# A change to a kernel

A Trainium2 kernel in raw Bass. Each change is traced through the code before it is run; then its result is given, and at the end why.

## The inputs

From the reference program:

~~~python
kernel_name = 'mk_adj_preln_d2_adj_256_10ca76'
~~~

The reference program's inputs, by name, type and shape:

~~~text
x: float32 [8, 2048, 256]
adj: int32 [2048, 2048]
L0_gnn_Wq: float32 [256, 256]
L0_gnn_bq: float32 [256]
L0_gnn_Wk: float32 [256, 256]
L0_gnn_bk: float32 [256]
L0_gnn_Wv: float32 [256, 256]
L0_gnn_bv: float32 [256]
L0_gnn_Wo: float32 [256, 256]
L0_gnn_bo: float32 [256]
L0_gnn_gamma: float32 [256]
L0_gnn_beta: float32 [256]
L1_gnn_W: float32 [4, 256, 64]
L1_gnn_a: float32 [4, 128]
~~~

## The kernel

This version passes the check below. Parts that the changes do not touch are left out, as marked.

~~~python
from contextlib import ExitStack
import concourse.bass as bass
from concourse import mybir
ALU = mybir.AluOpType
ACT = mybir.ActivationFunctionType
AX = mybir.AxisListType
F32 = mybir.dt.float32
F32R = mybir.dt.float32r
BF16 = mybir.dt.bfloat16
I32 = mybir.dt.int32
I8 = mybir.dt.int8
F8 = mybir.dt.float8e4
P = 128
F = 256
FH = F // P
N = 2048
NB = 8
H = 4
D = F // H
PAIRS = H // 2
BLK = N // P
TW = 512
T = N // TW
TB = TW // P
CHUNK = 256
KPC = CHUNK // P
CH = N // CHUNK
# ... lines 28 to 32 left out
SPC = PAIRS * KPC
STEPS = CH * SPC
HALF = STEPS // 2
CPH = CH // 2
BSTEPS = T * STEPS
GPH = CPH * PAIRS
NCONST = 10
LAG = 2
ES = 6
NS = GPH + 3
# ... lines 43 to 56 stand in the diff
    link(ins)
    dve.memset(eps_var, 0.0)
    for j in range(n):
        ins = dve.bn_aggr(mv[:, j, :], stats[:, j, :])
    link(ins)
def ln_rsqrt(dve, link, part, y, a, eps_var, mv):
    if part == 0:
        link(dve.tensor_scalar(eps_var, mv[:, :, 1], EPS, None, ALU.add))
        link(dve.tensor_scalar(y.bitcast(I32), eps_var.bitcast(I32), -0.5, MAGIC, ALU.mult, ALU.add))
    else:
        link(dve.scalar_tensor_tensor(out=a, in0=y, scalar=-0.5, in1=y, op0=ALU.mult, op1=ALU.mult))
        link(dve.tensor_tensor(a, a, eps_var, ALU.mult))
        link(dve.scalar_tensor_tensor(out=y, in0=a, scalar=1.5, in1=y, op0=ALU.add, op1=ALU.mult))
def linker(dve, chain, before, part=None):
    count = [0 if part is None else 2 + (2 + 3 * (part - 1) if part else 0)]
    def link(ins):
        count[0] += 1
        ins.then_inc(chain, 1)
        dve.wait_ge(chain, before + count[0])
    return link
def layer0(nc, mask, x, adjT, wqT, wkT, wvT, woT, bq, bk, bv, bo, gamma, beta, x1, nb):
    with ExitStack() as ctx:
        def sb(name, shape, dt=F32):
            return ctx.enter_context(nc.sbuf_tensor(name, shape, dt))
        def ps(name, shape, dt=F32):
# ... lines 82 to 88 stand in the diff
        ident = sb("ident", [P, P])
# ... lines 90 to 106 stand in the diff
        r_s = sb("r_s", [P, TW], F32R)
        ctxT = sb("ctxT", [P, PAIRS, TW])
        xr = sb("xr", [P, TB, F])
        hy = sb("hy", [P, TB, F])
# ... lines 111 to 116 left out
        psS = ps("psS", [P, 2, 2, TW])
        psN = ps("psN", [P, PAIRS, TW])
        psD = ps("psD", [P, TW])
        psM = ps("psM", [P, TW])
        const_in = sem("const_in")
        adj_in = [sem(f"adj_in{i}") for i in range(2)]
        mask_done = [sem(f"mask_done{i}") for i in range(2)]
# ... lines 124 to 146 stand in the diff
        num_done = sem("num_done")
        numcopy_done = sem("numcopy_done")
        sums_done = sem("sums_done")
        sums_read = sem("sums_read")
# ... lines 151 to 153 left out
        bcast_done = sem("bcast_done")
# ... lines 155 to 158 left out
        hr_done = sem("hr_done")
        hb_done = sem("hb_done")
        y_done = sem("y_done")
        yn_done = sem("yn_done")
        affine_chain = sem("affine_chain")
# ... lines 164 to 173 stand in the diff
        HALVES = 2 * T
        GROUPS = HALVES * GPH
        SUMS = T * (2 * GPH - PAIRS)
        def sums_until(half, i):
# ... lines 178 to 180 left out
        def place(s):
            return s % STEPS // SPC * KPC + s % KPC, s // KPC % PAIRS
        def chunk_sums_until(s):
            return s // SPC * KPC + s % KPC + 1
        def later_stage(s):
            half = s // HALF - 1
            tile, st = divmod(s - HALF, STEPS)
            if s >= BSTEPS + HALF - EARLY:
# ... lines 189 to 206 stand in the diff
                        sp.wait_ge(mask_done[k], t)
                    sp.dma_start(stage[k], adj_v[:, 8 * k:8 * k + 8, t * TW:(t + 1) * TW]).then_inc(adj_in[k], 16)
            def load_residual(b, t):
                sp.wait_ge(x1_out, b * (16 * T) + 16 * t + 16)
                sp.dma_start(xr[:, :, :], tile_of(x_v, b, t)).then_inc(xr_in, 16)
            def store(b, t):
                sp.wait_ge(o_done, b * T + t + 1)
# ... lines 214 to 241 stand in the diff
                for b in range(nb - 1):
                    batch(b, False)
            batch(nb - 1, True)
            sp.wait_ge(x1_out, nb * T * 16 + 16)
        @block.gpsimd
        def _(pool):
# ... lines 248 to 253 left out
            chain(pool.memset(ident[:, :], 0.0))
            pool.affine_select(out=ident[:, :], in_=ident[:, :], compare_op=ALU.not_equal, fill=1.0,
# ... lines 256 to 280 left out
            pool.wait_ge(const_in, 16 * NCONST)
            def step(b, s):
                half, ss, t, st = later_stage(s)
                i = ss - PICK_AT
                if half is not None and 0 <= i < GPH:
                    pair, slot = i % PAIRS, (half * GPH + i) % NS
                    if half % 2 == 0 and i < 2 * PAIRS:
                        if i >= PAIRS:
                            pool.wait_ge(norm_done, b * GROUPS + half * GPH + i + 1)
                            if half >= 2:
                                pool.wait_ge(oproj_done, b * (2 * T) + half)
                            pool.tensor_tensor(ctxT[:, pair, :], num[:, (slot - PAIRS) % NS, :], num[:, slot, :],
                                               ALU.add).then_inc(ctx_done, 1)
                    else:
                        pool.wait_ge(norm_done, b * GROUPS + half * GPH + i + 1)
                        before = (half, i - PAIRS) if i >= PAIRS else (half - 1, GPH + i - PAIRS)
                        pool.wait_ge(ctx_done, b * SUMS + sums_until(*before))
                        pool.tensor_tensor(ctxT[:, pair, :], ctxT[:, pair, :], num[:, slot, :], ALU.add)                            .then_inc(ctx_done, 1)
                if half is not None and half % 2 == 1 and ss == RES_AT + 2:
                    pool.wait_ge(hr_done, b * T + half // 2 + 1)
                    pool.tensor_tensor(hy[:, :, :], hy[:, :, :], b_o[:, None, :].to_broadcast([P, TB, F]),
                                       ALU.add).then_inc(hb_done, 1)
                if t is not None and st == LN_AT + 6:
                    pool.wait_ge(yn_done, b * T + t + 1)
                    pool.tensor_tensor(hy[:, :, :], hy[:, :, :], g_row[:, None, :].to_broadcast([P, TB, F]),
                                       ALU.mult).then_inc(affine_chain, 1)
                    pool.wait_ge(affine_chain, b * (2 * T) + 2 * t + 1)
                    pool.wait_ge(xr_in, b * (16 * T) + 16 * t + 16)
                    pool.tensor_tensor(hy[:, :, :], hy[:, :, :], xr[:, :, :], ALU.add).then_inc(affine_chain, 1)
                    pool.wait_ge(affine_chain, b * (2 * T) + 2 * t + 2)
# ... lines 311 to 365 stand in the diff
                    g = s // 2 - LAG
                    act.wait_ge(num_done, b * GROUPS + g + 1)
                    if g >= NS:
                        act.wait_ge(ctx_done, b * SUMS + sums_until((g - NS) // GPH, (g - NS) % GPH))
                    act.activation(num[:, g % NS, :], psN[:, g % PAIRS, :], ACT.Copy).then_inc(numcopy_done, 1)
                if half is not None and ss == SUMS_AT:
                    act.wait_ge(sums_done, b * (BSTEPS // 2) + (half + 1) * CPH * KPC)
                    if half >= 1:
                        act.wait_ge(r_done, b * HALVES + half)
                    act.activation(r_f[:, :], psD[:, :], ACT.Copy).then_inc(sums_read, 1)
                if half is not None and ss == SPLIT_AT:
                    act.wait_ge(inv_done, b * HALVES + half + 1)
                    if half >= 1:
                        act.wait_ge(bcast_done, b * GROUPS + half * GPH)
                    act.activation(r_s[:, :], r_f[:, :], ACT.Copy).then_inc(inv_hi_done, 1)
                if s < BSTEPS:
                    act.wait_ge(clip_done, b * BSTEPS + s + 1)
                    act.activation(e_sb[:, s % ES], e_sb[:, s % ES], ACT.Exp, scale=SCALE).then_inc(exp_done, 1)
                if half is not None and half % 2 == 1 and ss == RES_AT:
                    t = half // 2
# ... lines 386 to 475 stand in the diff
                if half is not None and 0 <= i < GPH:
                    slot = (half * GPH + i) % NS
                    dve.wait_ge(bcast_done, b * GROUPS + half * GPH + i + 1)
                    dve.wait_ge(numcopy_done, b * GROUPS + half * GPH + i + 1)
                    dve.tensor_tensor(num[:, slot, :], num[:, slot, :], psM[:, :], ALU.mult).then_inc(norm_done, 1)
            def step(b, s):
                half, ss, t, st = later_stage(s)
                if s % 2 == 0:
                    normalize(b, s)
                if t is not None and st in (PROJ_AT + 1, PROJ_AT + 3):
                    j = (st - PROJ_AT) // 2
                    dve.wait_ge(oproj_done, b * (2 * T) + 2 * t + j + 1)
                    dve.wait_ge(hb_done, b * T + t + 1)
                    dve.tensor_tensor(hy[:, 2 * j:2 * j + 2, :], psM[:, :].rearrange("p (a f) -> p a f", a=2),
                                      hy[:, 2 * j:2 * j + 2, :], ALU.add).then_inc(y_done, 1)
                if s < BSTEPS:
                    kb, _ = place(s)
                    cols = slice(s // STEPS * TW, (s // STEPS + 1) * TW)
                    if s >= ES:
                        dve.wait_ge(sums_done, b * (BSTEPS // 2) + chunk_sums_until(s - ES))
                    dve.wait_ge(scores_done, b * BSTEPS + s + 1)
                    dve.scalar_tensor_tensor(
                        out=e_sb[:, s % ES], in0=psS[:, s % 2], scalar=-CLIP_RAW,
                        in1=mask[:, kb, cols][:, None, :].to_broadcast([P, 2, TW]),
                        op0=ALU.max, op1=ALU.min).then_inc(clip_done, 1)
                if s % 2 == 1:
                    normalize(b, s)
                if half is not None and INV_AT <= ss < INV_AT + TB:
                    cols = slice((ss - INV_AT) * P, (ss - INV_AT + 1) * P)
                    if ss == INV_AT:
                        dve.wait_ge(sums_read, b * HALVES + half + 1)
                    ins = dve.reciprocal(r_f[:, cols], r_f[:, cols])
                    if ss == INV_AT + TB - 1:
                        ins.then_inc(inv_done, 1)
                if half is not None and ss == SPLIT_AT:
                    dve.wait_ge(inv_hi_done, b * HALVES + half + 1)
                    dve.scalar_tensor_tensor(out=r_s[:, :], in0=r_s[:, :].bitcast(F32), scalar=lo_rows[:, 0:1],
                                             in1=r_f[:, :], op0=ALU.mult, op1=ALU.add).then_inc(r_done, 1)
                if t is not None and LN_AT <= st < LN_AT + 6:
                    n = b * T + t
                    if st == LN_AT:
                        dve.wait_ge(y_done, 2 * n + 2)
                        ln_moments(dve, linker(dve, ln2_chain, n * LN), mv2, st2, var2[:, :], lambda j: hy[:, j, :], TB)
                    elif st < LN_AT + 5:
                        part = st - LN_AT - 1
                        ln_rsqrt(dve, linker(dve, ln2_chain, n * LN, part), part, rs2[:, :], tmp2[:, :], var2[:, :], mv2)
                    else:
                        for j in range(TB):
# ... lines 524 to 617 stand in the diff
                    return
                (kb, pair), g = place(u), u // KPC
                pe.wait_ge(exp_done, b * BSTEPS + u + 1)
                if u % KPC == 0 and g >= PAIRS:
                    pe.wait_ge(numcopy_done, b * GROUPS + g - 1)
                for i in range(2):
                    hd = 2 * pair + i
                    ins = pe.matmul(psN[64 * i:64 * i + 64, pair, :], v_sb[:, kb, hd * D:(hd + 1) * D],
                                    e_sb[:, u % ES, i, :], start=u % KPC == 0, stop=u % KPC == KPC - 1,
                                    skip_group_check=True)
                if u % KPC == KPC - 1:
                    ins.then_inc(num_done, 1)
            def denominators(b, u):
                if not 0 <= u < BSTEPS or place(u)[1] != PAIRS - 1:
                    return
                c = u // SPC % CPH
                first, last = u % HALF == KPC, u % HALF == HALF - 1
                if first and u >= HALF:
                    pe.wait_ge(sums_read, b * HALVES + u // HALF)
                for hd in range(H):
                    slot = (u - KPC * (PAIRS - 1 - hd // 2)) % ES
                    ins = pe.matmul(psD[32 * hd:32 * hd + 32, :], hot[:, c, :],
                                    e_sb[:, slot, hd % 2, :], start=first, stop=last,
                                    skip_group_check=True)
                ins.then_inc(sums_done, 1)
            def broadcast(b, s):
                half, ss, _, _ = later_stage(s)
                i = ss - PICK_AT
                if half is not None and 0 <= i < GPH:
                    n = half * GPH + i
                    if i == 0:
# ... lines 649 to 655 stand in the diff
                    j = (st - PROJ_AT) // 2
                    if j == 0:
                        pe.wait_ge(ctx_done, b * SUMS + sums_until(2 * t + 1, GPH - 1))
                    else:
                        pe.wait_ge(y_done, b * (2 * T) + 2 * t + 1)
                    for a in range(2):
                        col = (2 * j + a) * P
                        for pair in range(PAIRS):
                            ins = pe.matmul(psM[:, a * F:(a + 1) * F], ctxT[:, pair, col:col + P],
# ... lines 665 to 693 stand in the diff
KC = 4
KCH = BLK // KC
TT = 2
TH = T // TT
SW = TT * TW
# ... lines 699 to 706 left out
SIGN_LEAD = 10
# ... lines 708 to 721 left out
def layer1(nc, mask, x1, w, a1, a2, out, nb):
    with ExitStack() as ctx:
        def sb(name, shape, dt=F32):
            return ctx.enter_context(nc.sbuf_tensor(name, shape, dt))
        def ps(name, shape, dt=F32):
            return ctx.enter_context(nc.psum_tensor(name, shape, dt))
        def sem(name):
            return ctx.enter_context(nc.semaphore(name))
# ... lines 730 to 735 left out
        ident = sb("ident1", [P, P])
        xin = sb("xin1", [P, 2, TB, F])
        stats = sb("stats1", [P, TB, 6])
        mv = sb("mv1", [P, BLK, 2])
        var = sb("var1", [P, BLK])
        rs = sb("rs1", [P, BLK])
        tmp = sb("tmp1", [P, BLK])
        hT = sb("hT1", [P, FH, TW])
# ... lines 744 to 768 left out
        const_in = sem("const1_in")
# ... lines 770 to 774 left out
        x_in = [sem(f"x1_in{i}") for i in range(2)]
        ln_chain = sem("ln1_chain")
        h_done = sem("h1_done")
        tr_done = sem("tr1_done")
        hT_done = sem("hT1_done")
# ... lines 780 to 791 left out
        q_done = sem("q_done")
# ... lines 793 to 814 left out
        x_v = x1.rearrange("b (t j p) f -> b t p j f", p=P, j=TB)
        out_v = out.rearrange("b (t j p) f -> b t p j f", p=P, j=TB)
        def tile_of(v, b, t):
            return v[b:b + 1, t:t + 1].rearrange("o q p j f -> (o q p) j f")
# ... lines 819 to 832 left out
        def _(sp):
            def load_x(b, t):
                n = b * T + t
                if n >= 2:
                    sp.wait_ge(tr_done, n - 1)
                sp.dma_start(xin[:, t % 2], tile_of(x_v, b, t)).then_inc(x_in[t % 2], 16)
            def exchange_max(b):
                sp.wait_ge(mxp_done, b + 1)
# ... lines 841 to 860 left out
            def store(b, t):
                sp.wait_ge(fin_done, b * T + t + 1)
                sp.dma_start(tile_of(out_v, b, t), o_sb[:, TB * t:TB * t + TB, :]).then_inc(out_done[t], 16)
# ... lines 864 to 886 left out
        def _(pool):
            def mix(UN):
                b, u = divmod(UN, U)
                hd, t = divmod(u, T)
                r, blocks = red[:, UN % 2], slice(TB * t, TB * t + TB)
# ... lines 892 to 899 left out
            def divide(UN):
                b, u = divmod(UN, U)
                hd, t = divmod(u, T)
                r, blocks = red[:, UN % 2], slice(TB * t, TB * t + TB)
# ... lines 904 to 908 left out
            def finish(b, t):
                rows = slice(TB * t, TB * t + TB)
# ... lines 911 to 940 left out
        def _(act):
            def signs(n, part):
# ... lines 943 to 951 left out
                for k in (2 * part, 2 * part + 1):
                    ins = act.activation(ring_s[:, n % RING, k, :], eiB[:, V % 2, :], ACT.Sign,
                                         bias=ejb[:, b % 2, KC * c + k, hd:hd + 1])
# ... lines 955 to 963 left out
            for g in range(FIRST, LAST):
                n, part = divmod(g + SIGN_LEAD, 2)
# ... lines 966 to 1004 left out
        def _(dve):
# ... lines 1006 to 1041 left out
            def edge_terms(b):
# ... lines 1043 to 1046 left out
                rows = rs[:, :, None].to_broadcast([P, BLK, H])
# ... lines 1048 to 1119 left out
        def _(pe):
            def work(g):
# ... lines 1122 to 1128 left out
                for j in range(TB):
# ... lines 1130 to 1132 left out
                    for k in range(KC):
                        kb = KC * c + k
# ... lines 1135 to 1145 left out
            for g in range(FIRST, LAST):
# ... lines 1147 to 1160 left out
                for i in range(2):
                    for b, t in tile_at(g, WH_AT1[i]):
# ... lines 1163 to 1167 left out
                        for k in range(2):
                            nodes = slice((2 * i + k) * P, (2 * i + k + 1) * P)
# ... lines 1170 to 1180 left out
def build(nc, x, adjT, wqT, wkT, wvT, woT, bq, bk, bv, bo, gamma, beta, w, a1, a2, out):
    x1 = nc.dram_tensor("x_between", [NB, N, F], F32).ap()
# ... lines 1183 to 1208 left out
~~~

## The check

Each version is built for the chip and then run in the instruction-level simulator with its race detector on. The run must end, and the outputs must be finite and agree with the reference within bounds. A version can fail by a data race, a semaphore race, a deadlock, NaN or inf, wrong values, a read of memory that it has not written, or a refusal by the build. The simulator fills memory that was never written with NaN and refuses most reads of bytes that still belong to an earlier tile.

## Change 1, to the kernel above

~~~diff
--- before.py
+++ after.py
@@ -43,14 +43,13 @@
 LN = 13
 SUMS_AT, INV_AT, SPLIT_AT, PICK_AT, RES_AT = 2, 2, 6, 8, 8
 PROJ_AT, LN_AT = 2, 6
-QUERY_AT = (6, 9)
 EARLY = 2
 TAIL = HALF + LN_AT + 7 - EARLY
-STATS_AT = (-32, -16, 6, 11)
-H_AT = (-27, -11, 11, 16)
-TR_AT = (2, 7, 12, 17)
-Q_AT = 13
+STATS_AT = (-32, -25, -18, -11)
+H_AT = (-27, -20, -13, -6)
+K_AT = (1, 5, 9, 13)
 MASK_AT = 5
+GAP = 18
 def ln_moments(dve, link, mv, stats, eps_var, rows, n):
     for j in range(n):
         ins = dve.bn_stats(stats[:, j, :], rows(j))
@@ -82,7 +81,7 @@
             return ctx.enter_context(nc.psum_tensor(name, shape, dt))
         def sem(name):
             return ctx.enter_context(nc.semaphore(name))
-        w_s = sb("w_s", [P, 2, 3 * FH, F], F32R)
+        w_s = sb("w_s", [P, 3 * FH, F])
         w_o = sb("w_o", [P, FH, F])
         b_q, b_k = sb("b_q", [P, PAIRS]), sb("b_k", [P, PAIRS])
         b_v, b_o, g_row, be_row = (sb(n, [P, F]) for n in ("b_v", "b_o", "g_row", "be_row"))
@@ -90,17 +89,17 @@
         hot = sb("hot", [P, CPH, 32])
         lo_rows = sb("lo_rows", [P, 1])
         pick = sb("pick", [P, GPH, P], F32R)
-        xin = sb("xin", [P, 2, TB, F])
+        xin = sb("xin", [P, T, TB, F])
+        hT = sb("hT", [P, 2, FH, TW])
         qT = sb("qT", [P, PAIRS, N])
-        kS = sb("kS", [P, H, N], F32R)
+        kT = sb("kT", [P, PAIRS, N])
         v_sb = sb("v_sb", [P, BLK, F])
         stats = sb("stats", [P, TB, 6])
         mv = sb("mv", [P, TB, 2])
         var = sb("var", [P, TB])
-        rs = sb("rs", [P, BLK])
-        nmr = sb("nmr", [P, BLK])
+        rs = sb("rs", [P, 2, BLK])
+        nmr = sb("nmr", [P, 2, BLK])
         tmp = sb("tmp", [P, TB])
-        qM = sb("qM", [P, 2, 2, H, TW], F32R)
         e_sb = sb("e_sb", [P, ES, 2, TW])
         num = sb("num", [P, NS, TW])
         r_f = sb("r_f", [P, TW])
@@ -124,23 +123,18 @@
         ident_done = sem("ident_done")
         consts_done = sem("consts_done")
         pool_chain = sem("pool_chain")
-        x_in = [sem(f"x_in{i}") for i in range(2)]
+        x_in = [sem(f"x_in{i}") for i in range(T)]
         ln_chain, ln2_chain = sem("ln_chain"), sem("ln2_chain")
         stats_done = sem("stats_done")
         h_done = sem("h_done")
         tr_done = sem("tr_done")
-        w_hi_done, w_lo_done = sem("w_hi_done"), sem("w_lo_done")
-        hT_hi_done, hT_lo_done = sem("hT_hi_done"), sem("hT_lo_done")
-        qT_done = sem("qT_done")
+        hT_done = [sem(f"hT_done{c}") for c in range(FH)]
         kproj_done = sem("kproj_done")
-        khi_done = sem("khi_done")
-        klo_done = sem("klo_done")
+        k_done = sem("k_done")
         vproj_done = sem("vproj_done")
         v_done = sem("v_done")
         qproj_done = sem("qproj_done")
-        qhi_done = sem("qhi_done")
-        qlo_once = sem("qlo_once")
-        qlo_done = sem("qlo_done")
+        q_done = sem("q_done")
         scores_done = sem("scores_done")
         clip_done = sem("clip_done")
         exp_done = sem("exp_done")
@@ -164,10 +158,6 @@
         o_done = sem("o_done")
         x1_out = sem("x1_out")
         stage = [e_sb[:, 0:4, :, :].rearrange("p s a w -> p (s a) w").bitcast(I32), num[:, 0:8, :].bitcast(I32)]
-        w_f = v_sb[:, 0:3 * FH, :]
-        def hT(t, part, c=None):
-            halves = qM[:, 1, part, FH * (t % 2):FH * (t % 2) + FH, :]
-            return halves if c is None else halves[:, c, :]
         adj_v = adjT.rearrange("(k p) n -> p k n", p=P)
         x_v = x.rearrange("b (t j p) f -> b t p j f", p=P, j=TB)
         x1_v = x1.rearrange("b (t j p) f -> b t p j f", p=P, j=TB)
@@ -189,18 +179,19 @@
                 tile, st = T, s - (BSTEPS + HALF - EARLY)
             return (half if 0 <= half < HALVES else None, s % HALF,
                     tile - 1 if 1 <= tile <= T else None, st)
-        def next_query(s):
-            t = s // STEPS + 1
-            return (t if t < T and s % STEPS < HALF else None), s % STEPS
+        def turned(t):
+            return psN if t else psS[:, 0]
+        def turned_at(t):
+            return K_AT[t - 1] + 1 if t else 0
         def tile_of(v, b, t):
             return v[bass.ds(b, 1), t:t + 1].rearrange("o q p j f -> (o q p) j f")
         block = ctx.enter_context(nc.Block())
         @block.sync
         def _(sp):
-            def load_x(b, t, first=False):
-                if not (first and t < 2):
-                    sp.wait_ge(tr_done, b * T + t - 1)
-                sp.dma_start(xin[:, t % 2], tile_of(x_v, b, t)).then_inc(x_in[t % 2], 16)
+            def load_x(b, t):
+                if b:
+                    sp.wait_ge(tr_done, (b - 1) * T + t + 1)
+                sp.dma_start(xin[:, t], tile_of(x_v, b, t)).then_inc(x_in[t], 16)
             def load_adjacency(t):
                 for k in range(2):
                     if t >= 1:
@@ -214,28 +205,23 @@
                 sp.dma_start(tile_of(x1_v, b, t), hy[:, :, :]).then_inc(x1_out, 16)
             def batch(b, last):
                 if not last:
-                    load_x(b + 1, 0)
-                    load_x(b + 1, 1)
-                for t in range(T - 1):
+                    for t in range(T):
+                        load_x(b + 1, t)
+                for t in range(T):
                     load_residual(b, t)
                     store(b, t)
-                load_residual(b, T - 1)
-                if not last:
-                    load_x(b + 1, 2)
-                    load_x(b + 1, 3)
-                store(b, T - 1)
-            load_x(0, 0, True)
-            load_x(0, 1, True)
-            for dst, src in ((w_f[:, 0:2], wkT), (w_f[:, 2:4], wvT), (w_f[:, 4:6], wqT), (w_o[:, :, :], woT)):
+            load_x(0, 0)
+            load_x(0, 1)
+            for dst, src in ((w_s[:, 0:2], wkT), (w_s[:, 2:4], wvT), (w_s[:, 4:6], wqT), (w_o[:, :, :], woT)):
                 sp.dma_start(dst, src.rearrange("(c p) n -> p c n", p=P)).then_inc(const_in, 16)
             sp.dma_start(b_q[:, :], bq).then_inc(const_in, 16)
             sp.dma_start(b_k[:, :], bk).then_inc(const_in, 16)
             for dst, src in ((b_v, bv), (b_o, bo), (g_row, gamma), (be_row, beta)):
                 sp.dma_start(dst[:, :], src.partition_broadcast(P)).then_inc(const_in, 16)
             load_adjacency(0)
-            load_x(0, 2, True)
+            load_x(0, 2)
+            load_x(0, 3)
             load_adjacency(1)
-            load_x(0, 3, True)
             load_adjacency(2)
             load_adjacency(3)
             if nb > 1:
@@ -311,55 +297,30 @@
                     pool.tensor_tensor(hy[:, :, :], hy[:, :, :], be_row[:, None, :].to_broadcast([P, TB, F]),
                                        ALU.add).then_inc(o_done, 1)
             for b in range(nb):
-                for s in range(HALF, BSTEPS + TAIL):
-                    step(b, s)
+                for s in range(BSTEPS + (GAP if b + 1 < nb else TAIL)):
+                    if s >= HALF:
+                        step(b, s)
+                    if b and s < TAIL - GAP:
+                        step(b - 1, BSTEPS + GAP + s)
         @block.scalar
         def _(act):
-            def q_high(b, t, pair):
-                act.wait_ge(qT_done, b * (T * PAIRS) + t * PAIRS + pair + 1)
-                for i in range(2):
-                    rows = slice(64 * i, 64 * i + 64)
-                    for j in range(2):
-                        ins = act.activation(qM[64 * j:64 * j + 64, t % 2, 0, 2 * pair + i, :],
-                                             qT[rows, pair, t * TW:(t + 1) * TW], ACT.Copy)
-                ins.then_inc(qhi_done, 1)
-            def q_low_twice(b, t, pair):
-                act.wait_ge(qlo_once, b * (T * PAIRS) + t * PAIRS + pair + 1)
-                for i in range(2):
-                    rows, other = slice(64 * i, 64 * i + 64), slice(64 - 64 * i, 128 - 64 * i)
-                    hd = 2 * pair + i
-                    ins = act.activation(qM[other, t % 2, 1, hd, :], qM[rows, t % 2, 1, hd, :].bitcast(F32), ACT.Copy)
-                ins.then_inc(qlo_done, 1)
             def prepare(b, v):
                 for t in range(T):
                     if v == H_AT[t]:
                         act.wait_ge(stats_done, b * T + t + 1)
                         for j in range(TB):
                             n = TB * t + j
-                            ins = act.activation(xin[:, t % 2, j, :], xin[:, t % 2, j, :], ACT.Relu,
-                                                 bias=nmr[:, n:n + 1], scale=rs[:, n:n + 1])
+                            ins = act.activation(xin[:, t, j, :], xin[:, t, j, :], ACT.Relu,
+                                                 bias=nmr[:, b % 2, n:n + 1], scale=rs[:, b % 2, n:n + 1])
                         ins.then_inc(h_done, 1)
-                    if v == TR_AT[t] + 1:
+                    if v == turned_at(t):
                         act.wait_ge(tr_done, b * T + t + 1)
-                        act.activation(hT(t, 0), psS[:, 0, :, :], ACT.Copy).then_inc(hT_hi_done, 1)
-                    pair = v - TR_AT[t] - 2
-                    if 0 <= pair < PAIRS:
-                        act.wait_ge(kproj_done, b * (T * PAIRS) + t * PAIRS + pair + 1)
-                        for i in range(2):
-                            rows = slice(64 * i, 64 * i + 64)
-                            ins = act.activation(kS[rows, 2 * pair + i, t * TW:(t + 1) * TW],
-                                                 psS[rows, 1, pair, :], ACT.Identity,
-                                                 bias=b_k[rows, pair:pair + 1])
-                        ins.then_inc(khi_done, 1)
-                    pair = v - TR_AT[t] - 3
-                    if 0 <= pair < PAIRS:
-                        act.wait_ge(qproj_done, b * (T * PAIRS) + t * PAIRS + pair + 1)
-                        act.activation(qT[:, pair, t * TW:(t + 1) * TW], psS[:, 0, pair, :], ACT.Identity,
-                                       bias=b_q[:, pair:pair + 1]).then_inc(qT_done, 1)
-                if 0 <= v - Q_AT < PAIRS:
-                    q_high(b, 0, v - Q_AT)
-                if 0 <= v - Q_AT - 3 < PAIRS:
-                    q_low_twice(b, 0, v - Q_AT - 3)
+                        act.activation(hT[:, t % 2, 0, :], turned(t)[:, 0, :], ACT.Copy).then_inc(hT_done[0], 1)
+                    if v == K_AT[t] + 1:
+                        for pair in range(PAIRS):
+                            act.wait_ge(kproj_done, b * (T * PAIRS) + t * PAIRS + pair + 1)
+                            act.activation(kT[:, pair, t * TW:(t + 1) * TW], psS[:, 1, pair, :], ACT.Identity,
+                                           bias=b_k[:, pair:pair + 1]).then_inc(k_done, 1)
             def step(b, s):
                 half, ss, _, _ = later_stage(s)
                 if s >= 2 * LAG and s % 2 == 0 and s < BSTEPS + 2 * LAG:
@@ -386,90 +347,59 @@
                     act.wait_ge(xr_in, b * (16 * T) + 16 * t + 16)
                     for j in range(TB):
                         n = TB * t + j
-                        ins = act.activation(hy[:, j, :], xr[:, j, :], ACT.Relu, bias=nmr[:, n:n + 1],
-                                             scale=rs[:, n:n + 1])
+                        ins = act.activation(hy[:, j, :], xr[:, j, :], ACT.Relu, bias=nmr[:, b % 2, n:n + 1],
+                                             scale=rs[:, b % 2, n:n + 1])
                     ins.then_inc(hr_done, 1)
-                t, st = next_query(s)
-                if t is not None and st - 1 in QUERY_AT:
-                    q_high(b, t, QUERY_AT.index(st - 1))
-                if t is not None and st - 4 in QUERY_AT:
-                    q_low_twice(b, t, QUERY_AT.index(st - 4))
             for v in range(-STEPS, TAIL):
-                if v == TR_AT[0]:
+                if v == K_AT[0]:
                     act.wait_ge(const_in, 16 * NCONST)
-                    act.activation(w_s[:, 0], w_f, ACT.Copy).then_inc(w_hi_done, 1)
                 prepare(0, v)
-                if v - MASK_AT in TR_AT:
-                    t = TR_AT.index(v - MASK_AT)
+                if v - MASK_AT in K_AT:
+                    t = K_AT.index(v - MASK_AT)
                     act.wait_ge(adj_in[1], 16 * (t + 1))
                     act.activation(mask[:, 8:16, t * TW:(t + 1) * TW], stage[1], ACT.Copy,
                                    bias=-CLIP_RAW, scale=2 * CLIP_RAW).then_inc(mask_done[1], 1)
             act.wait_ge(mask_done[0], T)
             act.wait_ge(mask_done[1], T)
-            if nb > 1:
-                for b in range(nb - 1):
-                    for s in range(BSTEPS + TAIL):
-                        step(b, s)
+            for b in range(nb):
+                for s in range(BSTEPS + (GAP if b + 1 < nb else TAIL)):
+                    step(b, s)
+                    if b and s < TAIL - GAP:
+                        step(b - 1, BSTEPS + GAP + s)
+                    if b + 1 < nb:
                         prepare(b + 1, s - BSTEPS)
-            for s in range(BSTEPS + TAIL):
-                step(nb - 1, s)
         @block.vector
         def _(dve):
-            def q_low(b, t, pair, i):
-                if i == 0:
-                    dve.wait_ge(qhi_done, b * (T * PAIRS) + t * PAIRS + pair + 1)
-                rows = slice(64 * i, 64 * i + 64)
-                hd = 2 * pair + i
-                ins = dve.scalar_tensor_tensor(
-                    out=qM[rows, t % 2, 1, hd, :], in0=qT[rows, pair, t * TW:(t + 1) * TW],
-                    scalar=0.0, in1=qM[rows, t % 2, 0, hd, :].bitcast(F32), op0=ALU.add, op1=ALU.subtract)
-                if i == 1:
-                    ins.then_inc(qlo_once, 1)
-            def prepare(b, v, first):
+            def prepare(b, v):
                 for t in range(T):
                     blocks = slice(TB * t, TB * t + TB)
                     if v == STATS_AT[t]:
-                        dve.wait_ge(x_in[t % 2], b * (8 * T) + 16 * (t // 2) + 16)
+                        dve.wait_ge(x_in[t], 16 * (b + 1))
                         ln_moments(dve, linker(dve, ln_chain, (b * T + t) * LN), mv, stats, var[:, :],
-                                   lambda j: xin[:, t % 2, j, :], TB)
+                                   lambda j: xin[:, t, j, :], TB)
                     part = v - STATS_AT[t] - 1
                     if 0 <= part < 4:
-                        if part == 0 and t == T - 1 and not first:
-                            dve.wait_ge(hr_done, b * T)
-                        ln_rsqrt(dve, linker(dve, ln_chain, (b * T + t) * LN, part), part, rs[:, blocks], tmp[:, :],
-                                 var[:, :], mv)
+                        ln_rsqrt(dve, linker(dve, ln_chain, (b * T + t) * LN, part), part, rs[:, b % 2, blocks],
+                                 tmp[:, :], var[:, :], mv)
                     if part == 3:
-                        dve.scalar_tensor_tensor(out=nmr[:, blocks], in0=mv[:, :, 0], scalar=-1.0, in1=rs[:, blocks],
-                                                 op0=ALU.mult, op1=ALU.mult).then_inc(stats_done, 1)
-                    if v == TR_AT[t] + 1:
-                        dve.wait_ge(hT_hi_done, b * T + t + 1)
-                        dve.scalar_tensor_tensor(out=hT(t, 1), in0=psS[:, 0, :, :], scalar=0.0,
-                                                 in1=hT(t, 0).bitcast(F32), op0=ALU.add, op1=ALU.subtract)\
-                           .then_inc(hT_lo_done, 1)
-                    pair = v - TR_AT[t] - 2
-                    if 0 <= pair < PAIRS:
-                        dve.wait_ge(khi_done, b * (T * PAIRS) + t * PAIRS + pair + 1)
-                        for i in range(2):
-                            rows = slice(64 * i, 64 * i + 64)
-                            other = slice(64 - 64 * i, 128 - 64 * i)
-                            cols = slice(t * TW, (t + 1) * TW)
-                            ins = dve.scalar_tensor_tensor(
-                                out=kS[other, 2 * pair + i, cols], in0=psS[rows, 1, pair, :],
-                                scalar=b_k[rows, pair:pair + 1],
-                                in1=kS[rows, 2 * pair + i, cols].bitcast(F32),
-                                op0=ALU.add, op1=ALU.subtract)
-                        ins.then_inc(klo_done, 1)
-                    j = v - TR_AT[t] - 4
+                        dve.scalar_tensor_tensor(out=nmr[:, b % 2, blocks], in0=mv[:, :, 0], scalar=-1.0,
+                                                 in1=rs[:, b % 2, blocks], op0=ALU.mult, op1=ALU.mult)\
+                           .then_inc(stats_done, 1)
+                    if v == turned_at(t):
+                        dve.wait_ge(tr_done, b * T + t + 1)
+                        dve.tensor_copy(hT[:, t % 2, 1, :], turned(t)[:, 1, :]).then_inc(hT_done[1], 1)
+                    if v == K_AT[t] + 2:
+                        for pair in range(PAIRS):
+                            dve.wait_ge(qproj_done, b * (T * PAIRS) + t * PAIRS + pair + 1)
+                            dve.tensor_scalar(qT[:, pair, t * TW:(t + 1) * TW], psS[:, 0, pair, :],
+                                              b_q[:, pair:pair + 1], None, ALU.add).then_inc(q_done, 1)
+                    j = v - K_AT[t] - 3
                     if 0 <= j < TB // 2:
                         n = TB * t + 2 * j
                         dve.wait_ge(vproj_done, b * (BLK // 2) + n // 2 + 1)
                         dve.tensor_tensor(v_sb[:, n:n + 2, :],
-                                          psN[:, j, :].rearrange("p (a f) -> p a f", a=2),
+                                          psS[:, 1, j, :].rearrange("p (a f) -> p a f", a=2),
                                           b_v[:, None, :].to_broadcast([P, 2, F]), ALU.add).then_inc(v_done, 1)
-                pair = v - Q_AT - 1
-                if 0 <= pair < PAIRS:
-                    for i in range(2):
-                        q_low(b, 0, pair, i)
             def normalize(b, s):
                 half, ss, _, _ = later_stage(s)
                 i = ss - PICK_AT
@@ -524,94 +454,85 @@
                             ins = dve.tensor_scalar(hy[:, j, :], hy[:, j, :], mv2[:, j, 0:1], rs2[:, j:j + 1],
                                                     ALU.subtract, ALU.mult)
                         ins.then_inc(yn_done, 1)
-                t, st = next_query(s)
-                for pair in range(PAIRS):
-                    for i in range(2):
-                        if t is not None and st == QUERY_AT[pair] + 2 + i:
-                            q_low(b, t, pair, i)
             for v in range(-STEPS, TAIL):
-                if v == TR_AT[0]:
-                    dve.wait_ge(w_hi_done, 1)
-                    dve.scalar_tensor_tensor(out=w_s[:, 1], in0=w_f, scalar=0.0, in1=w_s[:, 0].bitcast(F32),
-                                             op0=ALU.add, op1=ALU.subtract).then_inc(w_lo_done, 1)
-                prepare(0, v, True)
-                if v - MASK_AT in TR_AT:
-                    t = TR_AT.index(v - MASK_AT)
+                if v == K_AT[0]:
+                    dve.wait_ge(const_in, 16 * NCONST)
+                prepare(0, v)
+                if v - MASK_AT in K_AT:
+                    t = K_AT.index(v - MASK_AT)
                     dve.wait_ge(adj_in[0], 16 * (t + 1))
                     dve.tensor_scalar(mask[:, 0:8, t * TW:(t + 1) * TW], stage[0], 2 * CLIP_RAW, -CLIP_RAW,
                                       ALU.mult, ALU.add).then_inc(mask_done[0], 1)
             dve.wait_ge(consts_done, 1)
             dve.wait_ge(mask_done[0], T)
             dve.wait_ge(mask_done[1], T)
-            if nb > 1:
-                for b in range(nb - 1):
-                    for s in range(BSTEPS + TAIL):
-                        step(b, s)
-                        prepare(b + 1, s - BSTEPS, False)
-            for s in range(BSTEPS + TAIL):
-                step(nb - 1, s)
+            for b in range(nb):
+                for s in range(BSTEPS + (GAP if b + 1 < nb else TAIL)):
+                    step(b, s)
+                    if b and s < TAIL - GAP:
+                        step(b - 1, BSTEPS + GAP + s)
+                    if b + 1 < nb:
+                        prepare(b + 1, s - BSTEPS)
         @block.tensor
         def _(pe):
             def product(out, left, right):
-                terms = [(c, i, j) for c in range(FH) for i in range(2) for j in range(2)]
-                for n, (c, i, j) in enumerate(terms):
-                    ins = pe.matmul(out, left(i, c), right(j, c), start=n == 0, stop=n == len(terms) - 1)
+                for c in range(FH):
+                    ins = pe.matmul(out, left(c), right(c), start=c == 0, stop=c == FH - 1)
                 return ins
+            def turn(b, t, first):
+                pe.wait_ge(h_done, b * T + t + 1)
+                if t == 0 and not first:
+                    pe.wait_ge(clip_done, b * BSTEPS - 1)
+                if t == 1 and not first:
+                    pe.wait_ge(numcopy_done, b * GROUPS)
+                for c in range(FH):
+                    for j in range(TB):
+                        ins = pe.transpose(turned(t)[:, c, j * P:(j + 1) * P], xin[:, t, j, c * P:(c + 1) * P], ident[:, :])
+                ins.then_inc(tr_done, 1)
             def prepare(b, v, first):
+                n = b * (T * PAIRS)
                 for t in range(T):
-                    cols = slice(t * TW, (t + 1) * TW)
-                    if v == TR_AT[t]:
-                        pe.wait_ge(h_done, b * T + t + 1)
-                        if t:
-                            pe.wait_ge(qT_done, b * (T * PAIRS) + t * PAIRS)
-                        elif not first:
+                    if v == K_AT[t]:
+                        for c in range(FH):
+                            pe.wait_ge(hT_done[c], b * T + t + 1)
+                        if t == 0 and not first:
                             pe.wait_ge(clip_done, b * BSTEPS)
-                        for c in range(FH):
-                            for j in range(TB):
-                                ins = pe.transpose(psS[:, 0, c, j * P:(j + 1) * P],
-                                                   xin[:, t % 2, j, c * P:(c + 1) * P], ident[:, :])
-                        ins.then_inc(tr_done, 1)
-                    pair = v - TR_AT[t] - 1
-                    if 0 <= pair < PAIRS:
-                        if pair == 0:
-                            pe.wait_ge(hT_lo_done, b * T + t + 1)
-                        if t:
-                            pe.wait_ge(klo_done, b * (T * PAIRS) + (t - 1) * PAIRS + pair + 1)
-                        product(psS[:, 1, pair, :], lambda i, c: w_s[:, i, c, pair * P:(pair + 1) * P],
-                                lambda i, c: hT(t, i, c)).then_inc(kproj_done, 1)
-                    pair = v - TR_AT[t] - 2
-                    if 0 <= pair < PAIRS:
-                        product(psS[:, 0, pair, :], lambda i, c: w_s[:, i, 2 * FH + c, pair * P:(pair + 1) * P],
-                                lambda i, c: hT(t, i, c)).then_inc(qproj_done, 1)
-                    j = v - TR_AT[t] - 3
+                        for pair in range(PAIRS):
+                            if t:
+                                pe.wait_ge(v_done, n + (t - 1) * PAIRS + pair + 1)
+                            product(psS[:, 1, pair, :], lambda c: w_s[:, c, pair * P:(pair + 1) * P],
+                                    lambda c: hT[:, t % 2, c, :]).then_inc(kproj_done, 1)
+                        if t + 1 < T:
+                            turn(b, t + 1, first)
+                    if v == K_AT[t] + 1:
+                        for pair in range(PAIRS):
+                            if t:
+                                pe.wait_ge(q_done, n + (t - 1) * PAIRS + pair + 1)
+                            product(psS[:, 0, pair, :], lambda c: w_s[:, 2 * FH + c, pair * P:(pair + 1) * P],
+                                    lambda c: hT[:, t % 2, c, :]).then_inc(qproj_done, 1)
+                    j = v - K_AT[t] - 2
                     if 0 <= j < TB // 2:
-                        n = TB * t + 2 * j
-                        if t:
-                            pe.wait_ge(v_done, b * (BLK // 2) + n // 2 - 1)
-                        elif not first:
-                            pe.wait_ge(numcopy_done, b * GROUPS)
+                        pe.wait_ge(k_done, n + t * PAIRS + j + 1)
                         for a in range(2):
                             nodes = slice((2 * j + a) * P, (2 * j + a + 1) * P)
-                            ins = product(psN[:, j, a * F:(a + 1) * F], lambda i, c: hT(t, i, c)[:, nodes],
-                                          lambda i, c: w_s[:, i, FH + c, :])
+                            ins = product(psS[:, 1, j, a * F:(a + 1) * F], lambda c: hT[:, t % 2, c, nodes],
+                                          lambda c: w_s[:, FH + c, :])
                         ins.then_inc(vproj_done, 1)
-                if v == TAIL - 1:
-                    pe.wait_ge(qT_done, b * (T * PAIRS) + T * PAIRS)
-                    pe.wait_ge(klo_done, b * (T * PAIRS) + T * PAIRS)
-                    pe.wait_ge(v_done, b * (BLK // 2) + BLK // 2)
             def scores(b, s):
                 if s >= BSTEPS:
                     return
                 t, (kb, pair) = s // STEPS, place(s)
                 if s >= 2:
                     pe.wait_ge(clip_done, b * BSTEPS + s - 1)
-                if s % STEPS in (0, KPC):
-                    pe.wait_ge(qlo_done, b * (T * PAIRS) + t * PAIRS + pair + 1)
+                if s == 0:
+                    pe.wait_ge(k_done, (b + 1) * (T * PAIRS))
+                    pe.wait_ge(q_done, (b + 1) * (T * PAIRS))
+                if s == 1:
+                    pe.wait_ge(v_done, (b + 1) * (BLK // 2))
                 for i in range(2):
-                    hd = 2 * pair + i
-                    for part in range(2):
-                        ins = pe.matmul(psS[:, s % 2, i, :], kS[:, hd, kb * P:(kb + 1) * P],
-                                        qM[:, t % 2, part, hd, :], start=part == 0, stop=part == 1)
+                    rows = slice(64 * i, 64 * i + 64)
+                    ins = pe.matmul(psS[:, s % 2, i, :], kT[rows, pair, kb * P:(kb + 1) * P],
+                                    qT[rows, pair, t * TW:(t + 1) * TW], start=True, stop=True)
                 ins.then_inc(scores_done, 1)
             def numerators(b, u):
                 if not 0 <= u < BSTEPS:
@@ -649,7 +570,8 @@
                         pe.wait_ge(r_done, b * HALVES + half + 1)
                     else:
                         pe.wait_ge(norm_done, b * GROUPS + n)
-                    pe.matmul(psM[:, :], pick[:, i, :], r_s[:, :], start=True, stop=True).then_inc(bcast_done, 1)
+                    rows = slice(64 * (i % PAIRS), 64 * (i % PAIRS) + 64)
+                    pe.matmul(psM[:, :], pick[rows, i, :], r_s[rows, :], start=True, stop=True).then_inc(bcast_done, 1)
             def project(b, s):
                 _, _, t, st = later_stage(s)
                 if t is not None and st in (PROJ_AT, PROJ_AT + 2):
@@ -665,29 +587,36 @@
                                             w_o[:, pair, :], start=pair == 0, stop=pair == PAIRS - 1)
                     ins.then_inc(oproj_done, 1)
             def step(b, s):
+                if s > BSTEPS:
+                    project(b, s)
+                    broadcast(b, s)
+                    return
                 if s % 2:
                     return
+                if s == BSTEPS and b + 1 < nb:
+                    turn(b + 1, 0, False)
                 project(b, s)
                 broadcast(b, s)
                 scores(b, s)
                 scores(b, s + 1)
-                broadcast(b, s + 1)
+                if s < BSTEPS:
+                    broadcast(b, s + 1)
                 for of in (numerators, denominators):
                     of(b, s - LAG)
                     of(b, s + 1 - LAG)
             pe.wait_ge(ident_done, 1)
-            for v in range(TAIL):
-                if v == TR_AT[0] + 1:
-                    pe.wait_ge(w_lo_done, 1)
+            turn(0, 0, True)
+            pe.wait_ge(const_in, 16 * NCONST)
+            for v in range(GAP):
                 prepare(0, v, True)
             pe.wait_ge(consts_done, 1)
-            if nb > 1:
-                for b in range(nb - 1):
-                    for s in range(BSTEPS + TAIL):
-                        step(b, s)
+            for b in range(nb):
+                for s in range(BSTEPS + (GAP if b + 1 < nb else TAIL)):
+                    step(b, s)
+                    if b and s < TAIL - GAP:
+                        step(b - 1, BSTEPS + GAP + s)
+                    if b + 1 < nb:
                         prepare(b + 1, s - BSTEPS, False)
-            for s in range(BSTEPS + TAIL):
-                step(nb - 1, s)
 W1 = D + 2
 XW = D + 1
 PARTS = 3
~~~

### Trace

1. Hunks in order.
- Constants: STATS_AT, H_AT, K_AT=(1,5,9,13), GAP=18; QUERY_AT, TR_AT, Q_AT go.
- Buffers: w_s becomes F32 [P,6,F]; xin has T slots; new hT [P,2,2,512]; kT replaces kS; qM goes; rs and nmr get a batch-parity axis.
- Semaphores: x_in per tile, hT_done per half c, k_done, q_done; the hi/lo set goes.
- Helpers: `turned(t)` is psS[:,0] for t=0, else psN; `turned_at` gives 0,2,6,10.
- sync: load order and waits. gpsimd, scalar, vector, tensor: batch b-1's steps 146..154 interleave with steps 0..8 of b.
- PE: single products, `turn`, half-array scores (rows 64*i), half-array `pick[rows, i, :]`, step order after s=128.

2. Numbers: T=4, STEPS=32, HALF=16, BSTEPS=128, GPH=8, GROUPS=64, NS=11, TAIL=27. Space: w_s -6 KiB, xin +8, hT +8, kS to kT -16, qM -32 per partition, so SBUF shrinks.

3. LN front end. Does xin get overwritten early? `sp.wait_ge(tr_done, (b - 1) * T + t + 1)` holds the load until that tile's transposes have completed, and they follow ACT's Relu (h_done) and DVE's statistics. x_in[t] reaches 16(b+1), one load per batch in flight. Each tile's chain makes 2+2+9=13=LN increments, and the slots -32..-28, -25..-21, -18..-14, -11..-7 do not overlap. Closed.

4. rs/nmr parity. Batch b+1 writes the half last used by b-1, whose last Relu is at RES_AT, half 7, s=136. The wait on hr_done was removed. The order remains: Pool waits hr_done and posts hb_done; DVE waits `hb_done` at s=145 of b-1, before s=97 of b. Ordered through that line.

5. Can the first transpose of a new batch hit live scores? `turn(b + 1, 0, False)` at s=128 waits clip_done b*128-1 (b the new batch): clips 0..126 done, and psS[:,0] was last read by clip 126. psS[:,1] is written at v=1 after clip_done b*128. Ordered.

6. psN as transpose target, t=1, issued on PE at v=1 (s=129), waits numcopy_done b*64. Is there a cycle with ACT? ACT copies g=s//2-2 for s<132, so g=63 comes at s=130. It needs num_done 64, posted by PE at s=128. In the same ACT iteration, after the copy, prepare v=2 waits kproj_done (PE posted it before turn(1)) and then tr_done. The numcopy precedes the tr_done wait, so no cycle. For t=2 and 3, PE waits hT_done of t-1 at K_AT[t-1] before `turn(b, t + 1, first)`. ACT reads bank c=0 and DVE bank c=1, so no bank collision.

7. hT slots. Tile 2 is written at v=6 after tr_done for t=2; turn(2) is at v=5, after the last V products of tile 0 at v=4. The Trainium skill says matmuls complete in program order, so tr_done covers these reads.

8. psS during projections. K of tile t waits v_done n+2(t-1)+pair+1; V waits k_done n+2t+j+1; Q waits q_done of the previous tile, and Q of tile 0 follows both hT_done waits. For t=1: v_done n+1 then n+2; DVE posts the second at v=5, where PE needs it. That DVE work needs vproj from PE at v=4, and DVE's step(133) needs nothing beyond PE's step(133). No cycle. The last V add is v=13+3+1=17, the final trip of GAP=18.

9. Scores of the new batch. `s == 0` waits k_done and q_done (b+1)*8; `s == 1` waits v_done (b+1)*8 before psS[:,1] is overwritten and before v_sb is read. kT, qT and v_sb are overwritten only after kproj/qproj/vproj, which PE issues after scores 127 and numerators 127 (step(128) precedes prepare). Closed.

10. Row tiles. The Trainium skill warns that different row tiles must not write one bank together. Scores i=0 and i=1 write banks psS[:,s%2,0] and psS[:,s%2,1]; a bank keeps its row tile, and the next use waits on clip_done. Broadcast alternates rows 0 and 64 into psM, but waits `norm_done, b * GROUPS + n` between them. Operand starts match: both at 64*i. Values: psD rows are 32*hd+c, so pair's heads occupy 64*pair..+63, and i%PAIRS is the pair, since i=2c+pair. The building of pick is left out; the half contraction needs its nonzero rows for each output head to lie in that pair's 64 rows.

11. PE after s=128. At 128 broadcast(129) is skipped, then step(129) issues it; every s to 154 runs project and broadcast. u=126,127 run at s=128. Project st=2 is s=144 (ctx_done of half 7), st=4 is s=146, beside step(b+1,0). There PE issues scores 0 and 1, whose waits are met by DVE at s=145, then waits y_done from DVE s=145. DVE at step 147 waits oproj_done, with PE's project(146) not behind clip 2. No cycle.

12. State crossing batches. psD: u=2 has no sums_read wait, but ACT's psD read at s=130 precedes its hT copy for t=1 at v=2, which PE awaited. num slots: ACT's first copy of b+1 waits num_done, which follows PE's ctx_done wait at s=144. ctxT half 0: Pool waits norm_done, which follows PE's bcast after project 146. psM: first new broadcast waits r_done, after DVE's y add at 147. e_sb: clips wait scores_done after the old PE reads. hy: ACT's next write waits xr_in, whose load waits x1_out of the store. All ordered.

13. Start-up. turn(0,0) waits h_done; PE then waits const_in 160, and exactly ten loads post it. load_x(0,2) and load_x(0,3) come before load_adjacency(1), which waits mask_done; DVE's statistics at -18 and -11 do not depend on masks. Mask trips v=6,10,14,18 lie below 27. Biases are read after const_in at v=1. w_s, hT and kT are all written by their loads or copies before reading.

14. Operand rules: DVE tensor_scalar and tensor_tensor take one PSUM input; copies write SBUF; fp32 products replace split products, so precision should not fall. Each output stays within one bank.

15. Forecast: no fault found. The riskiest new access is turn(1) into psN while old numerators are being copied out, closed by `pe.wait_ge(numcopy_done, b * GROUPS)` with ACT copying g=63 at s=130 before its tr_done wait. Remaining doubt lies in the left-out pick code and long transitive orders. A pass is expected.

Verdict before the run: it passes the check (chance of passing: 82 in 100).

### Result

The version passed the check. It also gave the right result on a Trainium2 chip.

## Why change 1 passed

A near version deadlocked:

~~~text
DeadlockException: Deadlock detected!
simulate(): machine quiescent with 55 timeline(s) still parked — deadlock:
  core 0 I-103: parked on SemWait { wait: SyncWait { sync_type: semaphore, id: 145, ant_name: Some("o_done"), wait_mode: sem_ge_imm, wait_value: Some(4), wait_reg: None }, receive_overhead_ns: 0 }
  core 0 I-15896: parked on SemWait { wait: SyncWait { sync_type: semaphore, id: 122, ant_name: Some("v_done"), wait_mode: sem_ge_imm, wait_value: Some(16), wait_reg: None }, receive_overhead_ns: 29 }
[cut]
~~~

From that version to this one:

~~~diff
--- before.py
+++ after.py
@@ -50,5 +50,5 @@
 K_AT = (1, 5, 9, 13)
 MASK_AT = 5
-GAP = 17
+GAP = 18
 def ln_moments(dve, link, mv, stats, eps_var, rows, n):
     for j in range(n):
~~~

The easiest break is the length of the gap between batches. In DVE's `prepare`, the last V add of a batch has `j = v - K_AT[t] - 3` with t=3 and j=1, so it runs at v=13+3+1=17. For every batch after the first, `prepare(b + 1, s - BSTEPS)` stops at v=GAP-1. `GAP = 18` makes v=17 the final trip.

With `GAP = 17` the trips end at v=16. PE still issues its last V product at v=13+2+1=16, but DVE never adds it. Batch 0 is spared because DVE's start-up loop is `range(-STEPS, TAIL)` and TAIL is 27, so it posts 8. Batch 1 posts 7, and v_done stops at 15. At s=1 PE runs `pe.wait_ge(v_done, (b + 1) * (BLK // 2))`, which asks for 16. That is the printed wait of I-15896.

The other wait, o_done for 4, fits `sp.wait_ge(o_done, b * T + t + 1)` in the store of batch 0's tile 3. The second half of its projection (s=146) and its normalization come after batch 1's step 0, where PE is parked, so it is likely a consequence.

The rule comes from the code: every increment of a batch's preparation that its first waits count must be issued within the trips of the loop that prepares that batch.

The trace in hindsight. Step 8 decided it: "The last V add is v=13+3+1=17, the final trip of GAP=18" is the margin whose loss the near version shows.

Step 11 has one false phrase: scores 0 and 1 have waits "met by DVE at s=145". Only the last v_done comes then. The last q_done comes from DVE at v=15 (s=143), and the last k_done from ACT at v=14 (s=142). The conclusion stands.

Step 10 relied on the left-out building of `pick`. The passing values settle that doubt for this run, and the chip run gave the right result too. The long transitive orders of step 12 met no race report in the simulator.

To carry over. When preparation of the next batch is fitted into a fixed number of steps, compute the last trip of every engine's stage from its offsets, and check that each increment counted by the next batch's first waits falls inside that range, separately from the first batch's longer loop.
